# A change to a kernel

A Trainium2 kernel in Tile for eight cores. Each change is traced through the code before it is run; then its result is given, and at the end why.

## The reference

~~~python
import numpy as np
import jax
import jax.numpy as jnp
def _softmax(x, axis=-1):
    return jax.nn.softmax(x, axis=axis)
def _gelu(x):
    return jax.nn.gelu(x, approximate=True)
def _silu(x):
    return jax.nn.silu(x)
def _sigmoid(x):
    return jax.nn.sigmoid(x)
def _layernorm(x, axis=-1, eps=1e-05):
    m = jnp.mean(x, axis=axis, keepdims=True)
    v = jnp.var(x, axis=axis, keepdims=True)
    return (x - m) / jnp.sqrt(v + eps)
def _scatter_add(tgt, idx, src, axis=0):
    return tgt.at[idx].add(src)
def _segment_sum(src, seg, n):
    return jax.ops.segment_sum(src, seg, n)
kernel_name = 'mk_adaln_d1_jaxref_r8_9bf67d'
def setup_float32(seed: int=0):
    np.random.seed(seed)
    _w = jnp.asarray
    def _L0_attn_setup():
        import jax, jax.numpy as jnp
        import numpy as np
        DMODEL = 256
        HEADS = 16
        DHEAD = DMODEL // HEADS
        key = jax.random.key(0)
        ks = jax.random.split(key, 9)
        s = 0.02
        x = jax.random.normal(ks[0], (4, 256, DMODEL), dtype=jnp.float32)
        Wq = jax.random.normal(ks[1], (DMODEL, DMODEL), dtype=jnp.float32) * s
        bq = jax.random.normal(ks[2], (DMODEL,), dtype=jnp.float32) * s
        Wk = jax.random.normal(ks[3], (DMODEL, DMODEL), dtype=jnp.float32) * s
        bk = jax.random.normal(ks[4], (DMODEL,), dtype=jnp.float32) * s
        Wv = jax.random.normal(ks[5], (DMODEL, DMODEL), dtype=jnp.float32) * s
        bv = jax.random.normal(ks[6], (DMODEL,), dtype=jnp.float32) * s
        Wo = jax.random.normal(ks[7], (DMODEL, DMODEL), dtype=jnp.float32) * s
        bo = jax.random.normal(ks[8], (DMODEL,), dtype=jnp.float32) * s
        return {'x': x, 'Wq': Wq, 'bq': bq, 'Wk': Wk, 'bk': bk, 'Wv': Wv, 'bv': bv, 'Wo': Wo, 'bo': bo}
    _L0_attn_in = _L0_attn_setup()
    def _L0_ffn_setup():
        import jax, jax.numpy as jnp
        import numpy as np
        NUM_EXPERTS = 8
        TOP_K = 2
        EMB = 256
        MLP = 512
        B, S = (4, 128)
        key = jax.random.key(0)
        ks = jax.random.split(key, 5)
        scale_x = 1.0
        return {'x': jax.random.normal(ks[0], (B, S, EMB), dtype=jnp.float32), 'gate_kernel': jax.random.normal(ks[1], (EMB, NUM_EXPERTS), dtype=jnp.float32) / np.sqrt(EMB), 'w0_kernel': jax.random.normal(ks[2], (NUM_EXPERTS, EMB, MLP), dtype=jnp.float32) / np.sqrt(EMB), 'w1_kernel': jax.random.normal(ks[3], (NUM_EXPERTS, EMB, MLP), dtype=jnp.float32) / np.sqrt(EMB), 'wo_kernel': jax.random.normal(ks[4], (NUM_EXPERTS, MLP, EMB), dtype=jnp.float32) / np.sqrt(MLP)}
    _L0_ffn_in = _L0_ffn_setup()
    _L0_c = _w((lambda *s: np.random.randn(*s).astype(np.float32) * 0.05)(4, 256))
    _L0_wmod = _w((lambda *s: np.random.randn(*s).astype(np.float32) * 0.05)(256, 6 * 256) * 256 ** (-0.5))
    _d = {'L0_attn_x': _L0_attn_in['x'], 'L0_attn_Wq': _L0_attn_in['Wq'], 'L0_attn_bq': _L0_attn_in['bq'], 'L0_attn_Wk': _L0_attn_in['Wk'], 'L0_attn_bk': _L0_attn_in['bk'], 'L0_attn_Wv': _L0_attn_in['Wv'], 'L0_attn_bv': _L0_attn_in['bv'], 'L0_attn_Wo': _L0_attn_in['Wo'], 'L0_attn_bo': _L0_attn_in['bo'], 'L0_ffn_gate_kernel': _L0_ffn_in['gate_kernel'], 'L0_ffn_w0_kernel': _L0_ffn_in['w0_kernel'], 'L0_ffn_w1_kernel': _L0_ffn_in['w1_kernel'], 'L0_ffn_wo_kernel': _L0_ffn_in['wo_kernel'], 'L0_c': _L0_c, 'L0_wmod': _L0_wmod}
    _x0 = _d['L0_attn_x']
    _d['L0_attn_x'] = jax.random.normal(jax.random.fold_in(jax.random.key(0), 1), (4, 256, 256), dtype=_x0.dtype)
    del _x0
    return _d
def reference_float32(L0_attn_x, L0_attn_Wq, L0_attn_bq, L0_attn_Wk, L0_attn_bk, L0_attn_Wv, L0_attn_bv, L0_attn_Wo, L0_attn_bo, L0_ffn_gate_kernel, L0_ffn_w0_kernel, L0_ffn_w1_kernel, L0_ffn_wo_kernel, L0_c, L0_wmod):
    def _L0_attn_ref(x, Wq, bq, Wk, bk, Wv, bv, Wo, bo):
        import jax, jax.numpy as jnp
        import numpy as np
        DMODEL = 256
        HEADS = 16
        DHEAD = DMODEL // HEADS
        b, l, _ = x.shape
        q = (x @ Wq + bq).reshape(b, l, HEADS, DHEAD)
        k = (x @ Wk + bk).reshape(b, l, HEADS, DHEAD)
        v = (x @ Wv + bv).reshape(b, l, HEADS, DHEAD)
        a = jnp.einsum('blhd,bLhd->bhlL', q, k) * (1.0 / DHEAD)
        a = jax.nn.softmax(a, axis=-1)
        prefinal = jnp.einsum('bhlL,bLhd->blhd', a, v)
        out = prefinal.reshape(b, l, HEADS * DHEAD) @ Wo + bo
        return out
    def _L0_ffn_ref(x, gate_kernel, w0_kernel, w1_kernel, wo_kernel):
        import jax, jax.numpy as jnp
        import numpy as np
        NUM_EXPERTS = 8
        TOP_K = 2
        EMB = 256
        MLP = 512
        B, S = (4, 128)
        gate_logits = jnp.einsum('bsd,de->bse', x, gate_kernel)
        top_k_weights, top_k_indices = jax.lax.top_k(gate_logits, TOP_K)
        top_k_weights = jax.nn.softmax(top_k_weights.astype(jnp.float32), axis=-1).astype(x.dtype)
        one_hot = jax.nn.one_hot(top_k_indices, NUM_EXPERTS, dtype=x.dtype)
        combine = jnp.einsum('bsk,bske->bse', top_k_weights, one_hot)
        h0 = jnp.einsum('bsd,edm->bsem', x, w0_kernel)
        h1 = jnp.einsum('bsd,edm->bsem', x, w1_kernel)
        inter = jax.nn.silu(h0) * h1
        out = jnp.einsum('bse,bsem,emd->bsd', combine, inter, wo_kernel)
        return out
    x = L0_attn_x
    mod = (_silu(L0_c) @ L0_wmod).reshape(L0_c.shape[0], 6, 1, -1)
    sa, ca, ga, sb, cb, gb = (mod[:, 0], mod[:, 1], mod[:, 2], mod[:, 3], mod[:, 4], mod[:, 5])
    ga = (2 * (ga >= 0) - 1) * jnp.maximum(jnp.abs(ga), 0.25)
    gb = (2 * (gb >= 0) - 1) * jnp.maximum(jnp.abs(gb), 0.25)
    h = _layernorm(x, axis=-1) * (1 + ca) + sa
    x = x + ga * _L0_attn_ref(h, L0_attn_Wq, L0_attn_bq, L0_attn_Wk, L0_attn_bk, L0_attn_Wv, L0_attn_bv, L0_attn_Wo, L0_attn_bo)
    h = _layernorm(x, axis=-1) * (1 + cb) + sb
    x = x + gb * _L0_ffn_ref(h, L0_ffn_gate_kernel, L0_ffn_w0_kernel, L0_ffn_w1_kernel, L0_ffn_wo_kernel)
    return x
_drawn_inputs = setup_float32
def setup_float32(seed=0):
    import zlib
    import numpy as np
    out = dict(_drawn_inputs(seed))
    spreads = {}
    factors = {'L0_attn_Wq': 8.0,
     'L0_attn_bq': 8.0,
     'L0_attn_Wk': 8.0,
     'L0_attn_bk': 8.0,
     'L0_attn_Wv': 8.0,
     'L0_attn_bv': 8.0,
     'L0_attn_Wo': 8.0,
     'L0_attn_bo': 7.72}
    for name, (base, spread) in spreads.items():
        noise = np.random.default_rng([zlib.crc32(name.encode()), seed]).standard_normal(out[name].shape)
        drawn = base * np.exp(spread * noise) if base else spread * noise
        out[name] = jnp.asarray(drawn.astype(out[name].dtype))
    for name, factor in factors.items():
        out[name] = (out[name] * factor).astype(out[name].dtype)
    return out
def setup_inputs():
    return {k: jnp.asarray(v).astype(jnp.bfloat16) for k, v in setup_float32(0).items()}
def reference(**inputs):
    out = reference_float32(**{k: v.astype(jnp.float32) for k, v in inputs.items()})
    return jax.tree.map(lambda v: v.astype(jnp.bfloat16), out)
~~~

## The kernel

This version passes the check below.

~~~python
import concourse.bass as bass
from concourse import mybir
from concourse.libnrt import (
    PhysicalAddress,
    get_dma_mask_from_physical,
    logical_to_physical_core_id,
)
AF = mybir.ActivationFunctionType
ALU = mybir.AluOpType
AX = mybir.AxisListType
ET = mybir.EngineType
BF = mybir.dt.bfloat16
F32 = mybir.dt.float32
N_EXPERTS = 8
N_DENSE = 1
CAP = 64
BANK = 2048
def input_shard_spec():
    batch = ("core_a", "core_b")
    return {"L0_attn_x": (batch, None, None), "L0_c": (batch, None)}
def kernel(tc, ins, outs):
    nc = tc.nc
    with (
        tc.sbuf_pool(name="sb", bufs=1) as sb,
        tc.psum_pool(name="ps", bufs=1) as ps,
        nc.allow_non_contiguous_dma(reason="bias and condition columns"),
        nc.allow_low_precision(reason="bf16 operands"),
    ):
        every = sb.tile([128, 8, 256], BF, name="every")
        with tc.manual_schedule(engines={ET.PE, ET.DVE, ET.Activation, ET.SP, ET.Pool}):
            mine, spid = compute(tc, nc, sb, ps, ins, outs)
        gather(tc, nc, every, mine, spid, outs[0])
def gather(tc, nc, every, mine, spid, out):
    with tc.collective(replica_groups=[list(range(8))], shared_outs=[every[:]], sems=1) as cc:
        (recv,) = cc.sems
        for arm in tc.SwitchCoreId([ET.Pool], n=256):
            rank = arm.logical % 8
            me = int(arm) % 128
            core = lambda r: logical_to_physical_core_id(arm.logical - rank + r, arm.node_id_4, trn_type="TRN2")
            if rank == 0:
                cc.wait_entry_barrier(synchronizes=[])
                total = sum(bin(get_dma_mask_from_physical(core(r), me)).count("1") for r in range(1, 8))
                cc.wait_inc(recv, 2 * total, acquire=[every[:]])
            else:
                pa = PhysicalAddress.from_phys(core(0))
                for i in range(2):
                    cc.remote_dma(
                        every[:, rank, i * 128 : i * 128 + 128], mine[i][:], remote_sem=recv, pid=pa.pnc, routing_id=pa.rid,
                        dma_engine_mask=get_dma_mask_from_physical(me, core(0)),
                    )
    o_view = out.rearrange("b (h p) d -> p (b h) d", p=128)
    for i in range(2):
        nc.scalar.dma_start(out=o_view[:, 0, i * 128 : i * 128 + 128], in_=mine[i][:])
    nc.sync.dma_start(out=o_view[:, 1:8, :], in_=every[:, 1:8, :], cond=spid == 0)
def rsqrt(act, out, var, tmp, eps):
    act.activation(tmp, var, AF.Ln, bias=eps)
    act.activation(out, tmp, AF.Exp, scale=-0.5)
def compute(tc, nc, sb, ps, ins, outs):
    pe, dve, act, pool = nc.tensor, nc.vector, nc.scalar, nc.gpsimd
    def bank(name, shape, b, dtype=F32):
        return ps.tile(shape, dtype, name=name, offset=b * BANK)
    def tile(name, shape, dtype=BF):
        return sb.tile(shape, dtype, name=name)
    x, c, wmod = ins["L0_attn_x"], ins["L0_c"], ins["L0_wmod"]
    x_sb = tile("x_sb", [128, 2, 256])
    nc.sync.dma_start(out=x_sb[:], in_=x[0].rearrange("(t p) d -> p t d", p=128))
    cT = tile("cT", [128, 2])
    act.dma_start(out=cT[:], in_=c[0].rearrange("(k p) -> p k", p=128))
    act.preload_act_table_set("natural_log_exp_and_others")
    wm = tile("wm", [128, 2, 1536])
    wm_src = wmod.rearrange("(k p) n -> p k n", p=128)
    def load_mod(lo, hi):
        nc.sync.dma_start(out=wm[:, :, lo:hi], in_=wm_src[:, :, lo:hi])
    def load_w(name):
        t = tile("w" + name, [128, 2, 256])
        nc.sync.dma_start(out=t[:], in_=ins["L0_attn_W" + name].rearrange("(k p) n -> p k n", p=128))
        return t
    bpad = tile("bpad", [1, 2, 16, 32])
    brow = tile("brow", [1, 256])
    def load_bpad(i, name):
        pool.dma_start(out=bpad[:, i, :, 0:16], in_=ins["L0_attn_b" + name].rearrange("(h j) -> h j", j=16).unsqueeze(0))
    warm = tile("warm", [128, 512])
    dve.memset(warm[:], 0.0)
    wq_pad = tile("wq_pad", [128, 2, 16, 32])
    wk_pad = tile("wk_pad", [128, 2, 16, 32])
    mpad = tile("mpad", [128, 4, 2, 4, 32])
    v_sb = tile("v_sb", [128, 2, 16, 17])
    one = tile("one", [1, 128])
    bvrow = tile("bvrow", [128, 256])
    dve.memset(bpad[:, :, :, 16:32], 0.0)
    dve.memset(bpad[:, 1, :, 16:17], 1.0)
    dve.memset(one[:], 1.0)
    dve.memset(wk_pad[:], 0.0)
    dve.memset(wq_pad[:], 0.0)
    onef = tile("onef", [128, 1], F32)
    pool.memset(onef[:], 1.0)
    eps = tile("eps", [128, 1], F32)
    pool.memset(eps[:], 1e-5)
    load_bpad(1, "k")
    load_bpad(0, "q")
    pool.memset(bvrow[:].bitcast(F32), 0.0)
    ident = tile("ident", [128, 128])
    pool.memset(ident[:], 1.0)
    pool.affine_select(
        out=ident[:], in_=ident[:], compare_op=ALU.is_equal, fill=0.0, base=0,
        pattern=[[-1, 128]], channel_multiplier=1,
    )
    pool.memset(v_sb[:, :, :, 16:17], 1.0)
    ppid = pe.partition_id()
    load_mod(0, 512)
    wk = load_w("k")
    wq = load_w("q")
    wv = load_w("v")
    nc.sync.dma_start(out=bvrow[0:1, :], in_=ins["L0_attn_bv"][:].unsqueeze(0))
    load_mod(512, 768)
    load_mod(768, 1280)
    load_mod(1280, 1536)
    wo = load_w("o")
    gate = tile("gate", [128, 2, 8])
    w0s, w1s, wos = ([tile(f"{n}_{e}", [128, k, m]) for e in range(N_EXPERTS)] for n, k, m in (("w0", 2, 512), ("w1", 2, 512), ("wo", 4, 256)))
    def load_e(n, t, e):
        nc.sync.dma_start(out=t[e][:], in_=ins[f"L0_ffn_{n}_kernel"][e].rearrange("(k p) n -> p k n", p=128))
    for es in ((0,), (1,), (2, 3), (4, 5), (6, 7)):
        for e in es:
            load_e("w0", w0s, e)
            load_e("w1", w1s, e)
        for e in es:
            load_e("wo", wos, e)
    spid = nc.sync.partition_id()
    def warm_up(b, n, cols=512):
        w_ps = bank(f"warm_ps{b}", [128, 512], b)
        for _ in range(n):
            pe.matmul(w_ps[:, 0:cols], warm[:, 0:128], warm[:, 0:cols], start=True, stop=True)
    warm_up(7, 6)
    cth = tile("cth", [128, 2], F32)
    sc = tile("sc", [128, 2])
    act.activation(cth[:], cT[:], AF.Exp, scale=-1.0)
    st1 = tile("st1", [128, 2, 6], F32)
    mv1 = tile("mv1", [128, 2, 2], F32)
    ve1 = tile("ve1", [128, 2], F32)
    rs1 = tile("rs1", [128, 2], F32)
    dve.bn_stats(st1[:, 0, :], x_sb[:, 0, :])
    dve.bn_stats(st1[:, 1, :], x_sb[:, 1, :])
    dve.bn_aggr(mv1[:, 0, :], st1[:, 0, :])
    dve.bn_aggr(mv1[:, 1, :], st1[:, 1, :])
    rsqrt(act, rs1[:], mv1[:, :, 1], ve1[:], eps[:])
    xc = tile("xc", [128, 2, 256])
    dg = tile("dg", [128, 2, 128])
    pool.tensor_scalar(xc[:, 1, :], x_sb[:, 1, :], mv1[:, 1, 0:1], None, op0=ALU.subtract)
    dve.tensor_scalar_add(cth[:], cth[:], 1.0)
    dve.reciprocal(cth[:], cth[:])
    dve.scalar_tensor_tensor(sc[:], cth[:], 2.0, cT[:], op0=ALU.mult, op1=ALU.mult)
    dve.tensor_scalar(xc[:, 0, :], x_sb[:, 0, :], mv1[:, 0, 0:1], None, op0=ALU.subtract)
    for t in range(2):
        dve.tensor_scalar(dg[:, t, :], ident[:], rs1[:, t : t + 1], None, op0=ALU.mult)
    sc_bc = tile("sc_bc", [128, 2, 128])
    pool.tensor_copy(sc_bc[:], sc[:].unsqueeze(2).broadcast_to([128, 2, 128]))
    pool.memset(mpad[:].rearrange("p i j h q -> p (i j h q)").bitcast(F32), 0.0)
    tri = tile("tri", [128, 128])
    slot = tile("slot", [128, CAP], F32)
    iota8 = tile("iota8", [128, 8], F32)
    pool.iota(iota8[:], pattern=[[1, 8]], base=0, channel_multiplier=0, allow_small_or_imprecise_dtypes=True)
    pool.memset(tri[:], 1.0)
    pool.affine_select(
        out=tri[:], in_=tri[:], compare_op=ALU.is_ge, fill=0.0, base=0, pattern=[[1, 128]], channel_multiplier=-1,
    )
    pool.iota(slot[:], pattern=[[1, CAP]], base=1, channel_multiplier=0, allow_small_or_imprecise_dtypes=True)
    pool.dma_start(out=brow[:], in_=ins["L0_attn_bo"][:].unsqueeze(0))
    pool.dma_start(out=gate[:], in_=ins["L0_ffn_gate_kernel"].rearrange("(k p) n -> p k n", p=128))
    pool.memset(slot[:, 20:], 1000.0)
    modT_ps = bank("modT_ps", [128, 12], 0)
    def mod_cols(dst, j0, j1):
        for j in range(j0, j1):
            for k in range(2):
                pe.matmul(dst[:, j - j0 : j - j0 + 1], wm[:, k, j * 128 : j * 128 + 128], sc[:, k : k + 1], start=k == 0, stop=k == 1)
    mod_cols(modT_ps, 0, 4)
    modT = tile("modT", [128, 4], F32)
    act.mul(modT[:, 0:2], modT_ps[:, 0:2], 0.5)
    act.activation(modT[:, 2:4], modT_ps[:, 2:4], AF.Identity, scale=0.5, bias=onef[:])
    dve.tensor_copy(wk_pad[:, :, :, 0:16], wk[:].rearrange("p k (h j) -> p k h j", j=16))
    dve.tensor_copy(wq_pad[:, :, :, 0:16], wq[:].rearrange("p k (h j) -> p k h j", j=16))
    hT = tile("hT", [128, 2, 256])
    hT_ps = [bank(f"hT_ps{k}", [128, 256], 2 + k) for k in range(2)]
    for t in range(2):
        for k in (1, 0):
            pe.matmul(hT_ps[k][:, t * 128 : t * 128 + 128], xc[:, t, k * 128 : k * 128 + 128], dg[:, t, :], start=True, stop=True)
    act.activation(hT[:, 1, :], hT_ps[1][:], AF.Identity, scale=modT[:, 3:4], bias=modT[:, 1:2])
    dve.tensor_scalar(hT[:, 0, :], hT_ps[0][:], modT[:, 2:3], modT[:, 0:1], op0=ALU.mult, op1=ALU.add)
    own = bass.ds((ppid % 2) * 128, 128)
    q_ps = [bank(f"q_ps{u}", [128, 2, 128], 1 + 3 * u) for u in range(2)]
    k_ps = [bank(f"k_ps{ch}", [128, 256], b) for ch, b in enumerate((2, 3, 5, 6))]
    q_sb = tile("q_sb", [128, 4, 128])
    k_sb = tile("k_sb", [128, 4, 256])
    def head_cols(w, k, ch):
        return w[:, k, ch * 4 : ch * 4 + 4, :].rearrange("p h j -> p (h j)")
    def bias_row(b, ch):
        return bpad[:, b, ch * 4 : ch * 4 + 4, :].rearrange("o h j -> o (h j)")
    qkb = tile("qkb", [128, 2, 4], F32)
    for b in range(2):
        for ch in range(4):
            pe.matmul(modT_ps[:, 4 + 4 * b + ch : 5 + 4 * b + ch], bias_row(b, ch), one[:, 0:1], start=True, stop=True)
    dve.tensor_copy(qkb[:].rearrange("p b c -> p (b c)"), modT_ps[:, 4:12])
    pe.matmul(q_ps[0][:], warm[:, 0:128], warm[:, 0:256], start=True, stop=False, skip_group_check=True)
    for ch in range(2):
        pe.matmul(q_ps[0][:, ch, :], bias_row(0, ch), one[:, 0:128], start=False, stop=False, skip_group_check=True)
    graw = tile("graw", [128, 2, 256], F32)
    gs = tile("gs", [128, 2, 256], F32)
    gt = tile("gt", [128, 2, 256], F32)
    g = tile("g", [128, 2, 256], F32)
    wo_ga = tile("wo_ga", [128, 2, 256])
    bo_ga = tile("bo_ga", [1, 256])
    def gate_cols(g_ps, j):
        for k in range(2):
            pe.matmul(g_ps, sc_bc[:, k, :], wm[:, k, j * 256 : j * 256 + 256], start=k == 0, stop=k == 1)
    def clamp(i, parts):
        if 0 in parts:
            pool.tensor_scalar(gs[:, i, :], graw[:, i, :], 0.0, 0.5, op0=ALU.is_ge, op1=ALU.subtract)
            pool.tensor_mul(gt[:, i, :], graw[:, i, :], gs[:, i, :])
        if 1 in parts:
            pool.tensor_scalar(gt[:, i, :], gt[:, i, :], 0.125, 4.0, op0=ALU.max, op1=ALU.mult)
        if 2 in parts:
            pool.tensor_mul(g[:, i, :], gt[:, i, :], gs[:, i, :])
    def q_proj(u):
        for j in range(2):
            for k in (1, 0):
                pe.matmul(
                    q_ps[u][:, j, :], head_cols(wq_pad, k, 2 * u + j), hT[:, k, own],
                    start=u == 1 and k == 1, stop=k == 0, skip_group_check=u == 0,
                )
    def q_copy(u):
        if u == 0:
            act.copy(q_sb[:, 0:2, :], q_ps[0][:])
        else:
            for j in range(2):
                act.activation(q_sb[:, 2 + j, :], q_ps[1][:, j, :], AF.Identity, bias=qkb[:, 0, 2 + j : 3 + j])
    def k_proj(ch):
        for k in (1, 0):
            pe.matmul(k_ps[ch][:], head_cols(wk_pad, k, ch), hT[:, k, :], start=k == 1, stop=k == 0)
    def k_copy(ch):
        if ch % 2 == 0:
            dve.tensor_scalar_add(k_sb[:, ch, :], k_ps[ch][:], qkb[:, 1, ch : ch + 1])
        else:
            act.activation(k_sb[:, ch, :], k_ps[ch][:], AF.Identity, bias=qkb[:, 1, ch : ch + 1])
    q_proj(0)
    k_proj(0)
    k_proj(1)
    q_copy(0)
    k_copy(0)
    k_copy(1)
    q_proj(1)
    k_proj(2)
    q_copy(1)
    k_copy(2)
    s_ps = [bank(f"s_ps{i}", [128, 2, 2, 256], 2 * i) for i in range(2)]
    def scores(u, order=[(j, gr) for j in range(2) for gr in range(4)]):
        for j, gr in order:
            ch = 2 * u + j
            r = slice(32 * gr, 32 * gr + 32)
            pe.matmul(s_ps[2 * u + gr // 2][:, gr % 2, j, :], q_sb[r, ch, :], k_sb[r, ch, :], start=True, stop=True)
    scores(0, [(0, 0), (0, 1), (0, 2), (1, 0), (1, 1), (0, 3), (1, 2), (1, 3)])
    k_proj(3)
    k_copy(3)
    v_ps = bank("v_ps", [128, 2, 256], 4)
    for t in range(2):
        for k in range(2):
            pe.matmul(v_ps[:, t, :], hT[:, k, t * 128 : t * 128 + 128], wv[:, k, :], start=k == 0, stop=False)
        pe.matmul(v_ps[:, t, :], tri[:], bvrow[:], start=False, stop=True)
    act.copy(v_sb[:, :, :, 0:16], v_ps[:].rearrange("p t (h j) -> p t h j", j=16))
    g0_ps = bank("g0_ps", [128, 256], 7)
    gate_cols(g0_ps[:], 2)
    qm = tile("qm", [128, 4, 128])
    pT = tile("pT", [128, 4, 2, 2, 2, 128])
    att = tile("att", [128, 2, 128])
    attT = tile("attT", [128, 2, 128])
    rsum = tile("rsum", [128, 4, 2, 2], F32)
    def row_max(i):
        s = i % 2
        m_out = mpad[:, i, :, 2 * s : 2 * s + 2, 16].rearrange("p j g -> p g j")
        dve.tensor_reduce(m_out, s_ps[i][:], axis=AX.X, op=ALU.max, negate=True)
    qm_args = {}
    m_banks = (6, 2, 4, 1)
    m_ps = {}
    def warm_into(t, n):
        for _ in range(n):
            pe.matmul(t, warm[:, 0:128], warm[:, 0:256], start=True, stop=True, skip_group_check=True)
    def shift_q(i, warmth=0):
        u = i // 2
        m_ps[i] = bank(f"m_ps{i}", [128, 2, 128], m_banks[i])
        warm_into(m_ps[i][:], warmth)
        pe.matmul(m_ps[i][:], ident[:], q_sb[:, 2 * u : 2 * u + 2, :], start=True, stop=False, skip_group_check=True)
    def shift_m(i):
        u, s = i // 2, i % 2
        for j in range(2):
            pe.matmul(m_ps[i][:, j, :], mpad[:, i, j].rearrange("p h j -> p (h j)"), ident[:], start=False, stop=True, skip_group_check=True)
        half = slice(64 * s, 64 * s + 64)
        qm_args[i] = qm[half, 2 * u : 2 * u + 2, :], m_ps[i][half]
    def shifted(i):
        u, s = i // 2, i % 2
        st = bank(f"st_ps{i}", [128, 2, 2, 2, 128], 2 * i)
        for j in range(2):
            ch = 2 * u + j
            for kc in range(2):
                for gg in range(2):
                    gr = 2 * s + gg
                    r = slice(32 * gr, 32 * gr + 32)
                    pe.matmul(st[:, gg, j, kc, :], k_sb[r, ch, kc * 128 : kc * 128 + 128], qm[r, ch, :], start=True, stop=True)
        return st
    def probs(i, st):
        act.activation(pT[:, i], st[:], AF.Exp, scale=1.0 / 16.0)
    o_ps = {}
    def weighted(i):
        u, s = i // 2, i % 2
        o_ps[i] = bank(f"o_ps{i}", [128, 2, 2, 17], 2 * i)
        for j in range(2):
            for gg in range(2):
                h = (2 * u + j) * 4 + 2 * s + gg
                for kc in range(2):
                    pe.matmul(o_ps[i][:, j, gg, :], pT[:, i, gg, j, kc, :], v_sb[:, kc, h, :], start=kc == 0, stop=kc == 1)
    def normalize(i):
        u, s = i // 2, i % 2
        dve.reciprocal(rsum[:, i], o_ps[i][:, :, :, 16])
        a = att[:, u, :].rearrange("p (j s g d) -> p j s g d", j=2, s=2, g=2)[:, :, s]
        dve.tensor_mul(a, o_ps[i][:, :, :, 0:16], rsum[:, i].unsqueeze(3).broadcast_to([128, 2, 2, 16]))
    t_ps = {}
    def att_bias(u):
        dve.tensor_copy(attT[:, u, :], t_ps[u][:])
    def att_transpose(u, bias=True):
        t_ps[u] = bank(f"t_ps{u}", [128, 128], 4 * u, BF)
        pe.transpose(t_ps[u][:], att[:, u, :], ident[:])
        if bias:
            att_bias(u)
    def exp(i, st, j):
        flat = "p g j c q -> p (g j c q)"
        cols = slice(0, 384) if j == 0 else slice(384, 1024)
        act.activation(pT[:, i].rearrange(flat)[:, cols], st[:].rearrange(flat)[:, cols], AF.Exp, scale=1.0 / 16.0)
    row_max(0)
    row_max(1)
    shift_q(0, 1)
    shift_m(0)
    act.copy(*qm_args[0])
    act.mul(graw[:, 0, :], g0_ps[:], 0.5)
    clamp(0, (0, 1, 2))
    pool.tensor_mul(wo_ga[:], wo[:], g[:, 0, :].unsqueeze(1).broadcast_to([128, 2, 256]))
    pool.tensor_mul(bo_ga[:], brow[:], g[0:1, 0, :])
    s_ps.append(bank("s_ps2", [128, 2, 2, 256], 4))
    scores(1, [(0, 0), (0, 1), (1, 0), (1, 1)])
    row_max(2)
    s0 = shifted(0)
    exp(0, s0, 0)
    shift_q(1)
    shift_m(1)
    act.copy(*qm_args[1])
    s_ps.append(bank("s_ps3", [128, 2, 2, 256], 6))
    scores(1, [(0, 2), (0, 3), (1, 2), (1, 3)])
    row_max(3)
    exp(0, s0, 1)
    s1 = shifted(1)
    shift_q(2)
    shift_m(2)
    exp(1, s1, 0)
    act.copy(*qm_args[2])
    exp(1, s1, 1)
    weighted(0)
    shift_q(3, 2)
    shift_m(3)
    s2 = shifted(2)
    probs(2, s2)
    dve.tensor_copy(*qm_args[3])
    normalize(0)
    x1 = bank("x1", [128, 256], 3)
    warm_into(x1[:], 1)
    s3 = shifted(3)
    warm_into(x1[:], 3)
    g1_ps = bank("g1_ps", [128, 256], 1)
    gate_cols(g1_ps[:], 5)
    pe.matmul(x1[:], ident[:], x_sb[:, bass.ds(ppid % 2, 1), :].rearrange("p o d -> p (o d)"), start=True, stop=False)
    weighted(1)
    normalize(1)
    probs(3, s3)
    weighted(2)
    normalize(2)
    rows_ps = bank("rows_ps", [128, 2, 256], 5)
    gate_cols(rows_ps[:, 0, :], 4)
    weighted(3)
    att_transpose(0, False)
    gate_cols(rows_ps[:, 1, :], 3)
    pe.matmul(x1[:], one[:], bo_ga[:], start=False, stop=False)
    normalize(3)
    att_bias(0)
    att_transpose(1)
    pe.matmul(x1[:], attT[:, 0, :], wo_ga[:, 0, :], start=False, stop=False)
    pe.matmul(x1[:], attT[:, 1, :], wo_ga[:, 1, :], start=False, stop=True)
    act.mul(graw[:, 1, :], g1_ps[:], 0.5)
    scale2 = tile("scale2", [128, 256], F32)
    shift2 = tile("shift2", [128, 256], F32)
    shift_b = tile("shift_b", [1, 256])
    act.activation(scale2[:], rows_ps[:, 0, :], AF.Identity, scale=0.5, bias=onef[:])
    act.mul(shift_b[:], rows_ps[0:1, 1, :], 0.5)
    act.mul(shift2[:], rows_ps[:, 1, :], 0.5)
    st2 = tile("st2", [128, 6], F32)
    mv2 = tile("mv2", [128, 2], F32)
    ve2 = tile("ve2", [128, 1], F32)
    rs2 = tile("rs2", [128, 1], F32)
    dve.bn_stats(st2[:], x1[:])
    dve.bn_aggr(mv2[:], st2[:])
    rsqrt(act, rs2[:], mv2[:, 1:2], ve2[:], eps[:])
    xc2 = tile("xc2", [128, 256])
    dg2 = tile("dg2", [128, 128])
    h2T = tile("h2T", [128, 2, 128])
    def center2(k):
        d = slice(k * 128, k * 128 + 128)
        dve.scalar_tensor_tensor(xc2[:, d], x1[:, d], mv2[:, 0:1], scale2[:, d], op0=ALU.subtract, op1=ALU.mult)
    center2(0)
    center2(1)
    dve.tensor_scalar(dg2[:], ident[:], rs2[:], None, op0=ALU.mult)
    h2_ps = [bank(f"h2_ps{k}", [128, 128], 2 * k) for k in range(2)]
    def shift_row(dst, k, w):
        pe.matmul(dst, shift_b[:, k * 128 : k * 128 + 128], one[:, 0:w], start=True, stop=False, skip_group_check=True)
    warm_up(7, 4)
    for k in (1, 0):
        shift_row(h2_ps[k][:], k, 128)
    warm_up(7, 1)
    for k in (0, 1):
        pe.matmul(h2_ps[k][:], xc2[:, k * 128 : k * 128 + 128], dg2[:], start=False, stop=True, skip_group_check=True)
    act.copy(h2T[:, 1, :], h2_ps[1][:])
    dve.tensor_copy(h2T[:, 0, :], h2_ps[0][:])
    h2 = tile("h2", [128, 256])
    junk = tile("junk", [128, 1], F32)
    act.activation(junk[:], onef[:], AF.Silu)
    x1_sb = tile("x1_sb", [128, 256], F32)
    gb = g[:, 1, :]
    clamp(1, (0, 1, 2))
    h_banks = ((7, 0), (4, 5), (6, 7))
    its = {}
    hs = {}
    def ffn_in(name, banks, parts, which=(0, 1), ms=range(4)):
        if name not in hs:
            hs[name] = [bank(f"{n}_{name}", [128, 4, 128], b) for n, b in zip(("h0", "h1"), banks)]
        for i in which:
            h, ws = hs[name][i], (w0s, w1s)[i]
            for e, src, cols in parts:
                for m in ms:
                    for k in range(2):
                        pe.matmul(h[:, m, cols], ws[e][:, k, m * 128 : m * 128 + 128], src[:, k, cols], start=k == 0, stop=k == 1)
    def gated(name):
        h0, h1 = hs[name]
        s0 = tile(f"s0_{name}", [128, 4, 128])
        its[name] = tile(f"it_{name}", [128, 4, 128])
        act.activation(s0[:], h0[:], AF.Silu)
        dve.tensor_mul(its[name][:], s0[:], h1[:])
    everyone = slice(0, 128)
    halves = (slice(0, CAP), slice(CAP, 2 * CAP))
    acc = tile("acc", [128, 256], F32)
    cw = tile("cw", [128, 8], F32)
    mine = [tile(f"mine{i}", [128, 128]) for i in range(2)]
    def dense_in(*part):
        ffn_in("d0", (4, 5), [(0, h2T, everyone)], *part)
    def lone_in():
        h_s = bank("h_s", [128, 2, 4, CAP], 6)
        for i, ws in enumerate((w0s, w1s)):
            for m in range(4):
                for k in range(2):
                    pe.matmul(h_s[:, i, m], ws[1][:, k, m * 128 : m * 128 + 128], xs_s[:, k], start=k == 0, stop=k == 1)
        return h_s
    def lone_gated(h_s):
        s0 = tile("s0_s", [128, 4, CAP])
        act.activation(s0[:], h_s[:, 0], AF.Silu)
        dve.tensor_mul(it_s[:], s0[:], h_s[:, 1])
    def lone_out():
        y = bank("y_s", [128, 128], 0)
        for m in range(4):
            for i, rows in enumerate(halves):
                pe.matmul(y[rows, :], it_s[:, m, :], wos[1][:, m, i * 128 : i * 128 + 128], start=m == 0, stop=m == 3)
        for i, rows in enumerate(halves):
            dve.tensor_mul(ys_s[rows, i, :], y[rows, :], gb[rows, i * 128 : i * 128 + 128])
    def dense_out(y):
        for m in range(4):
            pe.matmul(y[:], its["d0"][:, m, :], wos[0][:, m, :], start=m == 0, stop=m == 3)
    l_ps = bank("l_ps", [128, 8], 1)[:]
    count_ps = bank("count_ps", [128, 16], 0)
    cum_ps, cnt_ps = count_ps[:, 0:8], count_ps[0:1, 8:16]
    top = tile("top", [128, 8], F32)
    idx = tile("idx", [128, 8], mybir.dt.uint32)
    idf = tile("idf", [128, 2], F32)
    dl = tile("dl", [128, 1], F32)
    th = tile("th", [128, 1], F32)
    w12 = tile("w12", [128, 2], F32)
    cw2 = tile("cw2", [128, 8], F32)
    mask = tile("mask", [128, 8])
    pos = tile("pos", [128, 8], F32)
    most = tile("most", [1, 1], F32)
    flag = tile("flag", [1, 1], mybir.dt.int32)
    def pair_of(p):
        e = N_DENSE + 1 + 2 * p
        return e, e + 1
    n_pairs = (N_EXPERTS - N_DENSE) // 2
    pick_s = tile("pick_s", [128, CAP])
    pickw_s = tile("pickw_s", [128, 2, CAP])
    xs_s = tile("xs_s", [128, 2, CAP])
    it_s = tile("it_s", [128, 4, CAP])
    ys_s = tile("ys_s", [128, 2, 128])
    maskf = tile("maskf", [128, 8], F32)
    pick = [tile(f"pick_{p}", [128, 128]) for p in range(n_pairs)]
    pickw = [tile(f"pickw_{p}", [128, 128]) for p in range(n_pairs)]
    xs = tile("xs", [128, n_pairs, 2, 128])
    putT = tile("putT", [128, n_pairs + 1, 128])
    def pick_first(dst, e):
        dve.tensor_scalar(dst, slot[:], cum_ps[:, e : e + 1], maskf[:, e : e + 1], op0=ALU.is_equal, op1=ALU.mult)
    def pick_slots(eng, p):
        for e, cols in zip(pair_of(p), halves):
            eng.tensor_scalar(pick[p][:, cols], slot[:], pos[:, e : e + 1], None, op0=ALU.is_equal)
    def take_lone():
        for k in range(2):
            pe.matmul(take_s[:, k * CAP : k * CAP + CAP], h2[:, k * 128 : k * 128 + 128], pick_s[:], start=True, stop=True)
    def take(t_ps, p):
        for k in range(2):
            pe.matmul(t_ps[:, k, :], h2[:, k * 128 : k * 128 + 128], pick[p][:], start=True, stop=True)
    def turn():
        for p in range(n_pairs):
            pe.matmul(turn_ps[:, p], pickw[p][:], ident[:], start=True, stop=True)
        pe.matmul(turn_ps[:, n_pairs], pickw_s[:].rearrange("t i q -> t (i q)"), ident[:], start=True, stop=True)
        act.copy(putT[:], turn_ps[:])
    def weigh_slots(eng, p):
        for e, cols in zip(pair_of(p), halves):
            eng.tensor_scalar(pickw[p][:, cols], slot[:], pos[:, e : e + 1], cw[:, e : e + 1], op0=ALU.is_equal, op1=ALU.mult)
    def pair_in(p, *part):
        ffn_in(f"p{p}", h_banks[p], [(e, xs[:, p], cols) for e, cols in zip(pair_of(p), halves)], *part)
    ys = tile("ys", [128, n_pairs, 256])
    def pair_out(p, banks, n):
        for i, b in enumerate(banks):
            y = bank(f"yp_{p}_{i}", [128, n], b)
            d = slice(i * n, i * n + n)
            for m in range(4):
                for e, rows in zip(pair_of(p), halves):
                    pe.matmul(y[rows, :], its[f"p{p}"][:, m, rows], wos[e][:, m, d], start=m == 0, stop=m == 3)
            dve.tensor_mul(ys[:, p, d], y[:], gb[:, d])
    def put(p, which=(0, 1)):
        for i in which:
            pe.matmul(
                mo[i][:, 128:256], putT[:, p, :], ys[:, p, i * 128 : i * 128 + 128],
                start=False, stop=p == n_pairs - 1, skip_group_check=True,
            )
    def overflow():
        over = tile("over", [128, 8], F32)
        acc2 = tile("acc2", [128, 256], F32)
        dve.tensor_scalar(over[:], pos[:], 20.0, None, op0=ALU.is_gt)
        dve.tensor_mul(over[:], over[:], cw[:])
        dve.memset(acc2[:], 0.0)
        for e in range(N_DENSE, N_EXPERTS):
            ffn_in(f"o{e}", h_banks[2], [(e, h2T, everyone)])
            gated(f"o{e}")
            y = bank(f"yo_{e}", [128, 256], 0)
            for m in range(4):
                pe.matmul(y[:], its[f"o{e}"][:, m, :], wos[e][:, m, :], start=m == 0, stop=m == 3)
            dve.scalar_tensor_tensor(acc2[:], y[:], over[:, e : e + 1], acc2[:], op0=ALU.mult, op1=ALU.add)
        dve.tensor_mul(acc2[:], acc2[:], gb)
        for i in range(2):
            dve.tensor_add(mo[i][:, 128:256], mo[i][:, 128:256], acc2[:, i * 128 : i * 128 + 128])
    pool.memset(ys_s[:].bitcast(F32), 0.0)
    for k in range(2):
        pe.matmul(l_ps, h2T[:, k, :], gate[:, k, :], start=k == 0, stop=k == 1)
    dve.scalar_tensor_tensor(h2[:], xc2[:], rs2[:], shift2[:], op0=ALU.mult, op1=ALU.add)
    dve.max(top[:], l_ps)
    dve.tensor_scalar(mask[:], l_ps, top[:, 1:2], None, op0=ALU.is_ge)
    dve.max_index(idx[:], top[:], l_ps)
    dve.tensor_copy(maskf[:], mask[:])
    dve.tensor_copy(idf[:], idx[:, 0:2])
    pool.tensor_sub(dl[:], top[:, 0:1], top[:, 1:2])
    act.activation(th[:], dl[:], AF.Tanh, scale=0.5)
    act.copy(x1_sb[:], x1[:])
    pool.tensor_scalar(w12[:, 0:1], th[:], 0.5, 0.5, op0=ALU.mult, op1=ALU.add)
    pool.tensor_scalar(w12[:, 1:2], th[:], -0.5, 0.5, op0=ALU.mult, op1=ALU.add)
    dense_in((0,))
    pe.matmul(cum_ps, tri[:], mask[:], start=True, stop=True)
    pe.matmul(cnt_ps, tri[:, 127:128], mask[:], start=True, stop=True)
    pick_first(pick_s[:], 1)
    for e, cols in zip(pair_of(0), halves):
        pick_first(pick[0][:, cols], e)
    dve.tensor_mul(pos[:], cum_ps, mask[:])
    for p in range(1, n_pairs):
        pick_slots(pool, p)
    dense_in((1,), range(3))
    take_s = bank("take_s", [128, 2 * CAP], 2)
    take_a = [bank(f"take_a{i}", [128, 2, CAP], 1 + 2 * i) for i in range(2)]
    take_lone()
    act.copy(xs_s[:].rearrange("p k q -> p (k q)"), take_s[:])
    dense_in((1,), range(3, 4))
    for t_ps, cols in zip(take_a, halves):
        for k in range(2):
            pe.matmul(t_ps[:, k], h2[:, k * 128 : k * 128 + 128], pick[0][:, cols], start=True, stop=True)
        dve.tensor_copy(xs[:, 0, :, cols], t_ps[:])
    dve.tensor_reduce(most[:], cnt_ps[:, N_DENSE:], axis=AX.X, op=ALU.max)
    gated("d0")
    h_s = lone_in()
    dve.tensor_copy(flag[:], most[:])
    dve.tensor_scalar(cw[:], iota8[:], idf[:, 0:1], w12[:, 0:1], op0=ALU.is_equal, op1=ALU.mult)
    dve.tensor_scalar(cw2[:], iota8[:], idf[:, 1:2], w12[:, 1:2], op0=ALU.is_equal, op1=ALU.mult)
    dve.tensor_add(cw[:], cw[:], cw2[:])
    lone_gated(h_s)
    weigh_slots(pool, 0)
    weigh_slots(pool, 1)
    pair_in(0, (0,))
    take_b = [bank(f"take_b{b}", [128, 2, 128], b) for b in (3, 2)]
    take(take_b[0], 1)
    pair_in(0, (1,))
    gated("p0")
    act.copy(xs[:, 1], take_b[0][:])
    take(take_b[1], 2)
    act.copy(xs[:, 2], take_b[1][:])
    y_0 = bank("y_0", [128, 256], 1)
    dense_out(y_0)
    dve.scalar_tensor_tensor(acc[:], y_0[:], cw[:, 0:1], gb, op0=ALU.mult, op1=ALU.mult)
    weigh_slots(dve, 2)
    dve.tensor_scalar(
        pickw_s[:], slot[:].unsqueeze(1).broadcast_to([128, 2, CAP]), pos[:, 1:2], cw[:, 1:2], op0=ALU.is_equal, op1=ALU.mult,
    )
    pair_in(1)
    gated("p1")
    mo = [bank(f"mo{i}", [128, 256], 2 + i) for i in range(2)]
    for i in range(2):
        d = slice(i * 128, i * 128 + 128)
        dve.tensor_add(mo[i][:, 128:256], acc[:, d], x1_sb[:, d])
    pair_in(2)
    gated("p2")
    turn_ps = bank("turn_ps", [128, n_pairs + 1, 128], 1)
    turn()
    lone_out()
    pair_out(0, (5,), 256)
    pair_out(1, (4,), 256)
    pair_out(2, (6, 7), 128)
    for i in range(2):
        put(0, (i,))
        put(1, (i,))
        pe.matmul(mo[i][:, 128:256], putT[:, n_pairs, :], ys_s[:, i, :], start=False, stop=False, skip_group_check=True)
    put(2)
    most_rv = nc.values_load(
        flag[0:1, 0:1], engines=(ET.PE, ET.DVE, ET.Activation), min_val=0, max_val=128,
        skip_runtime_bounds_check_because="a count of the tokens of one expert",
    )
    with tc.If(most_rv > 20):
        overflow()
    dve.tensor_copy(mine[0][:], mo[0][:, 128:256])
    act.copy(mine[1][:], mo[1][:, 128:256])
    return mine, spid
~~~

## The check

Each version is built for the chip and then run in the instruction-level simulator with its race detector on. The run must end, and the outputs must be finite and agree with the reference within bounds. A version can fail by a data race, a semaphore race, a deadlock, NaN or inf, wrong values, a read of memory that it has not written, or a refusal by the build. The simulator fills memory that was never written with NaN and refuses most reads of bytes that still belong to an earlier tile. Tile gives a tile its slot at its first write; tiles of one tag take their slots in the order in which the code first writes them, while other ready work may be reordered; a deadlock over slots is found when the kernel is built.

## Change 1, to the kernel above

~~~diff
--- before.py
+++ after.py
@@ -637,7 +637,7 @@
         flag[0:1, 0:1], engines=(ET.PE, ET.DVE, ET.Activation), min_val=0, max_val=128,
         skip_runtime_bounds_check_because="a count of the tokens of one expert",
     )
-    with tc.If(most_rv > 20):
+    with tc.If(most_rv > 120):
         overflow()
     dve.tensor_copy(mine[0][:], mo[0][:, 128:256])
     act.copy(mine[1][:], mo[1][:, 128:256])
~~~

### Trace

1. The diff has one hunk. `with tc.If(most_rv > 20):` becomes `with tc.If(most_rv > 120):`. The body, `overflow()`, is unchanged. It touches `pos`, `cw`, `acc2`, its PSUM tiles in banks 0, 6 and 7, and `mo[0]` and `mo[1]` in banks 2 and 3. No tile, shape, offset, pool tag or semaphore is altered; only the runtime condition changes.

2. Legality of the new operand. `most_rv` comes from `nc.values_load(flag[0:1, 0:1], ..., min_val=0, max_val=128)`. The constant 120 lies inside that range, so the condition is neither always true nor always false, and `overflow()` is still traced and built. The comparison has the same form as before. Nothing here invites a refusal.

3. Who writes `flag`? `dve.tensor_reduce(most[:], cnt_ps[:, N_DENSE:], ...)` writes `most`, and `dve.tensor_copy(flag[:], most[:])` casts it to int32. `cnt_ps` is `tri[:, 127:128]` against `mask`. Since `tri` keeps 1.0 where column minus partition is at least 0, column 127 is all ones, so `cnt_ps` holds each expert's token count. `most` is therefore the largest count over experts 1 to 7. All of this precedes the load, and none of it changed.

4. What do the sparse paths cover? `pool.iota(slot[:], pattern=[[1, CAP]], base=1, ...)` gives 1 to 64 in columns 0 to 63. Then `pool.memset(slot[:, 20:], 1000.0)` overwrites columns 20 to 63. Columns 0 to 19 hold 1 to 20, and the other 44 hold 1000.

5. By hand: `pos` is the running count of an expert's tokens, times the mask. The first token has `pos` 1 and matches column 0. The tenth matches column 9, and the twentieth matches column 19. The twenty-first has `pos` 21, and no column holds 21. A count never exceeds 128, so 1000 never matches either. `pick_first` uses `cum_ps` and `maskf` to the same effect, and `weigh_slots` and `pickw_s` compare against the same `slot`. Tokens ranked 21 and above thus get no slot and no weight, for experts 1 to 7.

6. Where do those tokens get their share? Only in `overflow()`: `dve.tensor_scalar(over[:], pos[:], 20.0, None, op0=ALU.is_gt)`, multiplied by `cw`, then each expert from 1 to 7 run densely and added into `mo[i][:, 128:256]`. The old guard of 20 matched this bound and the slot bound exactly. With 120, counts from 21 to 120 leave the branch untaken and those shares are missing.

7. Does such a count occur with the given inputs? One core handles 128 tokens (`own` is 128 columns of its batch's 256), and top-2 gives 256 assignments over 8 experts, 32 on average. For all of experts 1 to 7 to stay at or below 20, they would hold at most 140, so expert 0 would need at least 116 of 128 tokens. Random gate weights on normalized rows make that implausible. A count above 120 for one expert is equally implausible. The branch is skipped on essentially every core.

8. How large is the loss? About 224 assignments go to experts 1 to 7, and at most 140 are kept, so around 84 per core are dropped, roughly two for every three tokens. A dropped term is a combine weight near one half, times an expert output of rms near 0.6, times `gb`, whose magnitude is at least 0.25. That is about 0.08 per element. Against an output of order 1, the overall error is several percent, with peaks of a few tenths. Bf16 rounding is well below this. The exact bounds of the check are not printed.

9. Does skipping the branch expose a race or stale data? Outside the branch, `mo` is written by `dve.tensor_add(mo[i][:, 128:256], ...)`, by `put` and by the matmul of `putT[:, n_pairs, :]` and `ys_s`, and read by the final copies. `acc2`, `over` and the `o{e}` tiles are used only inside it. Tile generates the semaphores on both paths. The values stay finite and written.

10. Weighing: build, ordering and memory coverage are unaffected. The certain fault is the gap between the slot limit of 20 and the guard of 120. The forecast is wrong but finite outputs; the remaining doubt is only whether the bounds are loose enough to admit an error of several percent.

Verdict before the run: it gives wrong values (chance of passing: 6 in 100).

### Result

The version gave wrong values.

~~~text
AssertionError: relative error 6.204583e-02 > 2e-2
assert 0.062045829670183995 < 0.02
~~~

## Trying a fix

Step 6 found it: the shares of ranks 21 to 120, lost under the guard of 120, give the error 0.062 against 0.02. `CAP` is 64, so 120 cannot be kept. Using all 64 slots, with both limits at `CAP`, keeps a higher guard without a gap.

~~~diff
--- before.py
+++ after.py
@@ -168,5 +168,4 @@
     pool.dma_start(out=brow[:], in_=ins["L0_attn_bo"][:].unsqueeze(0))
     pool.dma_start(out=gate[:], in_=ins["L0_ffn_gate_kernel"].rearrange("(k p) n -> p k n", p=128))
-    pool.memset(slot[:, 20:], 1000.0)
     modT_ps = bank("modT_ps", [128, 12], 0)
     def mod_cols(dst, j0, j1):
@@ -544,5 +543,5 @@
         over = tile("over", [128, 8], F32)
         acc2 = tile("acc2", [128, 256], F32)
-        dve.tensor_scalar(over[:], pos[:], 20.0, None, op0=ALU.is_gt)
+        dve.tensor_scalar(over[:], pos[:], float(CAP), None, op0=ALU.is_gt)
         dve.tensor_mul(over[:], over[:], cw[:])
         dve.memset(acc2[:], 0.0)
@@ -638,5 +637,5 @@
         skip_runtime_bounds_check_because="a count of the tokens of one expert",
     )
-    with tc.If(most_rv > 120):
+    with tc.If(most_rv > CAP):
         overflow()
     dve.tensor_copy(mine[0][:], mo[0][:, 128:256])
~~~

Slots now hold 1 to 64, so ranks up to 64 take the sparse path and only ranks above 64 take the dense one; none is lost or counted twice. No tile or PSUM bank changes. More shares pass through the bfloat16 `pickw`, `putT` and `ys` tiles, a rounding well below 0.02. A second fault in columns 20 to 63, hidden while they were empty, is the remaining risk, and a small one. Chance of passing: 94 in 100.

The patched version passed the check.

The pass confirms that shares lost for want of a slot made the error. It does not show whether any core ran `overflow()`, so the `float(CAP)` threshold and the guard at `CAP` are not proven singly, and the patched version was not run on a chip. The patch cures the fault and adds no ordering. It gives up part of the change: counts of 65 to 120 still take the branch.

## Why change 1 failed

The rule comes from the code: the `over` threshold must equal the last usable slot, and the guard must not exceed it. Before the change all three stood at 20, so each ranked token of the experts 1 to 7 was served by exactly one path. The memset of `slot` set the last usable slot to 20, below the 64 of `CAP`. A chip would be harmed too, since the same arithmetic drops the same terms.

The trace in hindsight. Steps 4 to 6 decided it, and they hold. Recounted: 7 × 20 = 140 kept at most, 256 − 140 = 116 for expert 0, 224 − 140 = 84 dropped at an even load, for 128 tokens. Step 7 (loads near 32) and step 8 (magnitudes) rested on estimates. The result settles the doubt about the bounds that steps 8 and 10 left open, in line with the forecast of several percent. The pass of the patched version bears out the cause; the count per expert was not run separately.

To carry over. When the guard of an overflow branch changes, check it against the last matchable slot and against the threshold inside the branch; work above the last slot is done by neither path where the guard or the threshold lies higher, and a threshold below the last slot counts work twice when the branch runs. A guard below the last slot loses nothing.
